# A change to a kernel

A Trainium2 kernel in raw Bass. Each change is traced through the code before it is run; then its result is given, and at the end why.

## The inputs

From the reference program:

~~~python
kernel_name = 'mk_hybrid_d2_jaxref_r8_187ce4'
~~~

The reference program's inputs, by name, type and shape:

~~~text
L0_attn_a_X: float32 [4, 512, 128]
L0_attn_a_Wq: float32 [128, 1024]
L0_attn_a_Wk: float32 [128, 256]
L0_attn_a_Wv: float32 [128, 256]
L0_attn_a_Wpost: float32 [1024, 128]
L0_attn_b_Wq: float32 [128, 256]
L0_attn_b_Wk: float32 [128, 256]
L0_attn_b_Wv: float32 [128, 128]
L0_attn_b_Wo: float32 [128, 128]
L0_attn_b_lambda_q1: float32 [8]
L0_attn_b_lambda_k1: float32 [8]
L0_attn_b_lambda_q2: float32 [8]
L0_attn_b_lambda_k2: float32 [8]
L0_attn_b_gamma: float32 [128]
L0_attn_b_beta: float32 [128]
L0_ffn_W_r: float32 [128, 128]
L0_ffn_W_k: float32 [128, 128]
L0_ffn_W_v: float32 [128, 128]
L0_ffn_mu_r: float32 [128]
L0_ffn_mu_k: float32 [128]
L1_attn_a_cpe1_w: float32 [128, 1, 3]
L1_attn_a_cpe1_b: float32 [128]
L1_attn_a_norm1_g: float32 [128]
L1_attn_a_norm1_b: float32 [128]
L1_attn_a_in_w: float32 [128, 128]
L1_attn_a_in_b: float32 [128]
L1_attn_a_actp_w: float32 [128, 128]
L1_attn_a_actp_b: float32 [128]
L1_attn_a_dwc_w: float32 [128, 1, 3]
L1_attn_a_dwc_b: float32 [128]
L1_attn_a_qk_w: float32 [128, 256]
L1_attn_a_qk_b: float32 [256]
L1_attn_a_lepe_w: float32 [128, 1, 3]
L1_attn_a_lepe_b: float32 [128]
L1_attn_a_out_w: float32 [128, 128]
L1_attn_a_out_b: float32 [128]
L1_attn_a_cpe2_w: float32 [128, 1, 3]
L1_attn_a_cpe2_b: float32 [128]
L1_attn_a_norm2_g: float32 [128]
L1_attn_a_norm2_b: float32 [128]
L1_attn_a_fc1_w: float32 [128, 512]
L1_attn_a_fc1_b: float32 [512]
L1_attn_a_fc2_w: float32 [512, 128]
L1_attn_a_fc2_b: float32 [128]
L1_attn_b_wq_w: float32 [128, 128]
L1_attn_b_wq_b: float32 [128]
L1_attn_b_wk_w: float32 [128, 128]
L1_attn_b_wk_b: float32 [128]
L1_attn_b_wv_w: float32 [128, 128]
L1_attn_b_wv_b: float32 [128]
L1_attn_b_wo_w: float32 [128, 128]
L1_attn_b_wo_b: float32 [128]
L1_ffn_w_router: float32 [128, 8]
L1_ffn_w_gating: float32 [128, 8]
L1_ffn_w_gate: float32 [8, 128, 512]
L1_ffn_w_up: float32 [8, 128, 512]
L1_ffn_w_down: float32 [8, 512, 128]
~~~

## The kernel

This version passes the check below. Parts that the changes do not touch are left out, as marked.

~~~python
from contextlib import ExitStack
import numpy as np
import concourse.bass as bass
from concourse import mybir
P = 128
C = 128
B = 4
T = 512
N = B * T
NT = N // P
TPC = T // P
HH = 4
D8 = 8
DA = 64
NE = 8
FF = 512
FB = FF // P
UNITS = HH * TPC
LEAD_A = 3
LEAD_N = 8
SPLIT8 = 3
ROWS8 = SPLIT8 * SPLIT8 * D8
SHIFT8 = 96
NSH = 2 * HH
EPS = 1e-5
F32 = mybir.dt.float32
BF16 = mybir.dt.bfloat16
ALU = mybir.AluOpType
ACT = mybir.ActivationFunctionType
AX = mybir.AxisListType
W_COLS = [
    ("a_wq", 1024), ("a_wk", 256), ("a_wv", 256), ("a_wpost", 1024),
    ("b_wq", 256), ("b_wk", 256), ("b_wv", 128), ("b_wo", 1024),
    ("c_wq", 128), ("c_wk", 128), ("c_wv", 128), ("c_wo", 512), ("c_vb", 128),
    ("f_wr", 128), ("f_wk", 128), ("f_wv", 128),
    ("m_in", 128), ("m_actp", 128), ("m_qk", 256), ("m_out", 128), ("m_fc1", 512), ("m_fc2", 512),
    ("e_route", 16), ("lam", 4 * D8),
]
K_COLS = [("ident", 128), ("mean", 128), ("rope", 128), ("ropeT", 128), ("block", 128), ("pick", 6)]
V_COLS = [
    "f_mur", "f_muk", "c_qb", "c_kb", "c_ob", "b_gamma", "b_beta",
    "cpe1_w0", "cpe1_w1", "cpe1_w2", "cpe1_b", "n1_g", "n1_b", "in_b", "actp_b",
    "dwc_w0", "dwc_w1", "dwc_w2", "dwc_b", "q_b", "k_b", "lepe_w0", "lepe_w1", "lepe_w2", "lepe_b",
    "out_b", "cpe2_w0", "cpe2_w1", "cpe2_w2", "cpe2_b", "n2_g", "n2_b",
    "fc1_b0", "fc1_b1", "fc1_b2", "fc1_b3", "fc2_b", "odd", "zero", "eps", "tiny",
]
LAMBDA_INIT = 0.8 - 0.6 * float(np.exp(-0.3 * 11))
def offsets(cols):
    at, out = 0, {}
    for name, n in cols:
        out[name] = (at, n)
        at += n
    return out, at
def few(g, n):
    return isinstance(g, int) and g < n
def run_groups(eng, ng, body, head=2, tail=2):
    loops = (ng - head - tail) // 3
    for g in range(head):
        body(g, g % 3, g // 3)
    with eng.Fori(0, loops) as t:
        for q in range(head, head + 3):
            body(3 * t + q, q % 3, t + q // 3)
    for g in range(3 * loops + head, ng):
        body(g, g % 3, g // 3)
def build(nc, x_in, wts, cst, vec, moe_w, stack_const, ident_bf, out):
    wofs, wn = offsets(W_COLS)
    kofs, kn = offsets(K_COLS)
    with ExitStack() as ctx:
        def sb(name, shape, dt=F32):
            return ctx.enter_context(nc.sbuf_tensor(name, shape, dt))
        sems = {}
        def sem(name):
            if name not in sems:
                sems[name] = ctx.enter_context(nc.semaphore(name))
            return sems[name]
        def dram(name, shape, dt):
            return nc.dram_tensor(name, shape, dt, kind="Internal").ap()
# ... lines 78 to 88 left out
        std = sb("std", [P, N])
# ... lines 90 to 98 left out
        osum = sq[:, 0:2 * T].rearrange("p (s t) -> p s t", s=2)
        osum3 = sq[:, 0:3 * T].rearrange("p (s t) -> p s t", s=3)
        n_inv = std[:, 2 * T:3 * T]
        onorm = std[:, 0:2 * T].rearrange("p (s t) -> p s t", s=2)
        maskrow = sq[:, N // 2:N].bitcast(BF16)
        mx = sb("mx", [P, UNITS])
# ... lines 105 to 109 left out
        ps = ctx.enter_context(nc.psum_tensor("ps", [P, 8, T], F32))
        def w(name, a=0, n=None):
            o, full = wofs[name]
            return wsb[:, o + a:o + a + (full - a if n is None else n)]
        def k(name):
            o, n = kofs[name]
            return ksb[:, o:o + n]
        def v(name):
            i = V_COLS.index(name)
            return vsb[:, i:i + 1]
        def ch(t, c):
            return t[:, c * T:(c + 1) * T]
        def bf_view(at, n):
            return arena[:, at:at + n // 2].bitcast(BF16)
# ... lines 124 to 148 left out
        def link(dve, ins):
            dchain[0] += 1
            ins.then_inc(sem("dve_chain"), 1)
            dve.wait_ge(sem("dve_chain"), dchain[0])
        def stage_end(eng, s):
            eng.drain().then_inc(sem("stage_done"), 1)
            eng.wait_ge(sem("stage_done"), 5 * s)
# ... lines 156 to 173 left out
        def ln_act(act, i, dst):
            for c in range(B):
                act.wait_ge(sem("ln_cent"), B * i + c + 1)
                nc.scalar.activation(ch(sq, c), ch(dst, c), ACT.Square).then_inc(sem("ln_sq"), 1)
            for c in range(B):
                act.wait_ge(sem("ln_var"), B * i + c + 1)
                nc.scalar.activation(dev[:, TPC * c:TPC * (c + 1)], bankB[c][:, 0:TPC], ACT.Sqrt, bias=v("eps")) \
                    .then_inc(sem("ln_std"), 1)
# ... lines 182 to 196 left out
        def conv_dve(dve, dst, src, c, center, left, right, bias):
            d, s = ch(dst, c), ch(src, c)
            link(dve, nc.vector.tensor_scalar(d, s, v(center), v(bias), ALU.mult, ALU.add))
            link(dve, nc.vector.scalar_tensor_tensor(d[:, 1:T], s[:, 0:T - 1], v(left), d[:, 1:T], ALU.mult, ALU.add))
            return nc.vector.scalar_tensor_tensor(d[:, 0:T - 1], s[:, 1:T], v(right), d[:, 0:T - 1],
                                                  ALU.mult, ALU.add)
        x_tok = sq[:, :].rearrange("p (t c) -> p t c", t=NT)
        def load_sp(sp):
            sp.dma_start(x_tok, x_in.rearrange("b (t p) c -> p (b t) c", p=P)).then_inc(sem("x_loaded"), 16)
            sp.dma_start(ksb[:, :], cst).then_inc(sem("const_loaded"), 16)
            sp.dma_start(vsb[:, :], vec).then_inc(sem("const_loaded"), 16)
            sp.dma_start(identb[:, :], ident_bf).then_inc(sem("const_loaded"), 16)
            sp.dma_start(wsb[:, :], wts).then_inc(sem("weights_loaded"), 16)
            sp.dma_start(moe[:, :, :, :], moe_w).then_inc(sem("moe_loaded"), 16)
            sp.wait_ge(sem("x_loaded"), 16)
            sp.wait_ge(sem("const_loaded"), 48)
        def load_pe(pe):
            pe.wait_ge(sem("x_loaded"), 16)
            pe.wait_ge(sem("const_loaded"), 48)
            for t in range(NT):
                nc.tensor.transpose(ps[:, t // TPC, (t % TPC) * P:(t % TPC + 1) * P], x_tok[:, t, :],
                                    k("ident")).then_inc(sem("x_turned"), 1)
        def load_act(act):
            for c in range(B):
                act.wait_ge(sem("x_turned"), TPC * (c + 1))
                nc.scalar.activation(ch(x, c), bankA[c], ACT.Copy).then_inc(sem("x_set"), 1)
        NQA, NKA = 8, 2
        NPA = NQA + NKA
        def aproj_pe(pe):
            ln_pe(pe, 0, x)
            pe.wait_ge(sem("weights_loaded"), 16)
            for b in range(B):
                pe.wait_ge(sem("ln_out"), b + 1)
                for j in range(NPA):
# ... lines 231 to 233 left out
                    if n >= 8:
                        pe.wait_ge(sem("a_lo"), n - 7)
                    lhs = w("a_wq", j * P, P) if j < NQA else w("a_wk", (j - NQA) * P, P)
                    nc.tensor.matmul(ps[:, n % 8, :], lhs, ch(xn, b), start=True, stop=True).then_inc(sem("a_proj"), 1)
            for t in range(NT):
                n = NPA * B + t
                if t < 8:
                    pe.wait_ge(sem("a_lo"), n - 7)
                else:
                    pe.wait_ge(sem("a_vset"), t - 7)
                nc.tensor.matmul(ps[:, n % 8, 0:HH * DA], xn[:, t * P:(t + 1) * P], w("a_wv"), start=True,
                                 stop=True).then_inc(sem("a_vproj"), 1)
        def aproj_act(act):
            ln_act(act, 0, xn)
            for n in range(NPA * B):
                act.wait_ge(sem("a_proj"), n + 1)
                if n >= 4:
                    act.wait_ge(sem(f"a_put{n % 4}"), 16 * (n // 4))
                    act.wait_ge(sem("a_lo"), n - 3)
                nc.scalar.activation(parts_out[:, n % 4, 0, :], ps[:, n % 8, :], ACT.Copy).then_inc(sem("a_hi"), 1)
            for t in range(NT):
                act.wait_ge(sem("a_vproj"), t + 1)
                nc.scalar.activation(v_wide[:, t, :], ps[:, (NPA * B + t) % 8, 0:HH * DA],
                                     ACT.Copy).then_inc(sem("a_vset"), 1)
        def aproj_dve(dve):
            ln_dve(dve, 0, x, xn)
            for n in range(NPA * B):
                dve.wait_ge(sem("a_hi"), n + 1)
                if n >= 4:
                    dve.wait_ge(sem(f"pool_put{n % 4}"), 16 * (n // 4))
                nc.vector.tensor_tensor(parts_out[:, n % 4, 1, :], ps[:, n % 8, :], parts_out[:, n % 4, 0, :],
                                        ALU.subtract).then_inc(sem("a_lo"), 1)
        def a_store(eng, part, ready, put):
            for n in range(NPA * B):
                b, j = n // NPA, n % NPA
                eng.wait_ge(sem(ready), n + 1)
                if j < NQA:
                    dst = a_q[HH * b + j // 2, part, :, 2 * (j % 2):2 * (j % 2) + 2, :].rearrange("d h t -> h d t")
                else:
                    g = HH * b + 2 * (j - NQA)
                    dst = a_k[g:g + 2, part, :, :]
                eng.dma_start(dst, parts_out[:, n % 4, part, :]).then_inc(sem(f"{put}{n % 4}"), 16)
        def aproj_sp(sp):
            a_store(sp, 0, "a_hi", "a_put")
            for t in range(NT):
                sp.wait_ge(sem("a_vset"), t + 1)
                b, i = t // TPC, t % TPC
                sp.dma_start(a_v[HH * b:HH * b + HH, :, i, :].rearrange("g p d -> p g d"),
                             v_wide[:, t, :].rearrange("p (g d) -> p g d", g=HH)).then_inc(sem("a_vput"), 16)
            for i in range(4):
                sp.wait_ge(sem(f"a_put{i}"), 16 * NPA * B // 4)
            sp.wait_ge(sem("a_vput"), 16 * NT)
        def aproj_pool(pool):
            for c in range(B):
                pool.wait_ge(sem("ln_out"), c + 1)
                nc.gpsimd.tensor_tensor(ch(x, c), ch(x, c), ch(xn, c), ALU.add).then_inc(sem("x_plus_n"), 1)
            a_store(pool, 1, "a_lo", "pool_put")
            for i in range(4):
                pool.wait_ge(sem(f"pool_put{i}"), 16 * NPA * B // 4)
        NGA = 16
        def aload(sp, g, m):
            s = sem(f"a_got{m}")
            sp.dma_start(st_a[m], a_q[bass.ds(g, 1), 0].rearrange("g d h t -> g d (h t)").broadcast_to([2, DA, HH * T])).then_inc(s, 16)
            sp.dma_start(st_b[m][0:DA], a_q[bass.ds(g, 1), 1].rearrange("g d h t -> (g d) h t")).then_inc(s, 16)
            sp.dma_start(ka[m], a_k[bass.ds(g, 1)].rearrange("g a d t -> (g a d) t")).then_inc(s, 16)
            sp.dma_start(st_c[m][0:DA], a_k[bass.ds(g, 1), 0].rearrange("g d t -> d g t")
                         .broadcast_to([DA, HH, T])).then_inc(s, 16)
            sp.dma_start(va[m][:, :, DA:2 * DA], a_v[bass.ds(g, 1)].rearrange("g p k d -> (g p) k d")).then_inc(s, 16)
        def a_sp(sp):
# ... lines 303 to 306 left out
            aload(sp, 1, 1)
            def body(g, m, o):
                if isinstance(g, int) and g + 2 >= NGA:
                    return
                if not (isinstance(g, int) and g == 0):
                    sp.wait_ge(sem("a_av"), UNITS * g)
                aload(sp, g + 2, (m + 2) % 3)
            run_groups(sp, NGA, body)
            sp.wait_ge(sem("a_sel"), 48)
        def a_pe(pe):
            def pass1(m, u, slot):
                h, i = u // TPC, u % TPC
                q = slice(i * P, (i + 1) * P)
                nc.tensor.matmul(score[slot], st_a[m][:, h, q], ka[m], start=True, stop=False)
                nc.tensor.matmul(score[slot], st_b[m][0:DA, h, q], st_c[m][0:DA, h, :], start=False,
                                 stop=True).then_inc(sem("a_s"), 1)
            def values(g, m, u, first):
                h, i = u // TPC, u % TPC
                pe.wait_ge(sem("a_exp"), UNITS * g + u + 1)
                if i == 0 and not (first and h < 2):
                    pe.wait_ge(sem("a_oset"), HH * g + h - 1)
                o = DA if h % 2 == 0 else 0
                nc.tensor.matmul(o_bank[h % 2], va[m][:, i, o:o + P], pbuf[:, u % 4, :], start=(i == 0),
                                 stop=(i == TPC - 1)).then_inc(sem("a_av"), 1)
            def turn_sums(g, pair):
                pe.wait_ge(sem("a_oset"), HH * g + 2 * pair + 2)
                for i in range(TPC):
                    for j in range(2):
                        last = nc.tensor.matmul(sh_bank[:, 2 * i + j:2 * i + j + 1], osum[:, j, i * P:(i + 1) * P],
                                                k("pick")[:, HH + j:HH + j + 1], start=True, stop=True)
                last.then_inc(sem("a_sums"), 1)
            def spread(g, pair):
                pe.wait_ge(sem("a_rec"), 2 * g + pair + 1)
                for i in range(TPC):
                    for j in range(2):
                        last = nc.tensor.matmul(sh_bank[DA * j:DA * j + DA, i * P:(i + 1) * P],
                                                rsum[:, 2 * i + j:2 * i + j + 1].broadcast_to([P, DA]), k("ident"),
                                                start=True, stop=True)
                last.then_inc(sem("a_spread"), 1)
            def project(g, m, pair, first):
                if pair == 0:
                    pe.wait_ge(sem("a_wset"), g + 1)
                    if not first:
                        pe.wait_ge(sem("a_add"), g)
                pe.wait_ge(sem("a_norm"), HH * g + 2 * pair + 2)
                nc.tensor.matmul(pr_bank, wog[:, m, pair * P:(pair + 1) * P], onorm[:, pair, :],
                                 start=(pair == 0), stop=(pair == 1)).then_inc(sem("a_pr"), 1)
            def turn_shift(g):
                pe.wait_ge(sem("a_shift"), g + 1)
                for i in range(TPC):
                    last = nc.tensor.matmul(sh_bank[0:NSH, i * P:(i + 1) * P], shift[:, i, :, :], identb[:, :],
                                            start=True, stop=True)
                last.then_inc(sem("a_turn"), 1)
            pe.wait_ge(sem("a_got0"), 80)
            for u in range(UNITS + LEAD_A):
# ... lines 362 to 366 left out
                pass1(u // UNITS, u % UNITS, u % 2)
            def body(g, m, o):
                first = isinstance(g, int) and g == 0
                if first:
                    pe.wait_ge(sem("a_sel"), 48)
                    pe.wait_ge(sem("a_ones"), 1)
                for u in range(UNITS):
                    h, i = u // TPC, u % TPC
                    ahead, u1 = 1 + (u + LEAD_A) // UNITS, (u + LEAD_A) % UNITS
                    if not (isinstance(g, int) and g + ahead >= NGA):
                        if u1 == 0:
                            pe.wait_ge(sem(f"a_got{(m + 2) % 3}"), 80 * (o + (m + 2) // 3 + 1))
                        pe.wait_ge(sem("a_max"), UNITS * (g + ahead) + u1 - 1)
                        pass1((m + ahead) % 3, u1, u1 % 2)
                    if i == 0:
                        pe.wait_ge(sem("a_shset"), HH * g + h + 1)
                    if not (first and u < 2):
                        pe.wait_ge(sem("a_exp"), UNITS * g + u - 1)
                    q = slice(i * P, (i + 1) * P)
                    nc.tensor.matmul(tscore[u % 2], ka[m][:, q], st_a[m][:, h, :], start=True, stop=False)
                    nc.tensor.matmul(tscore[u % 2], st_c[m][0:DA + NSH, h, q], st_b[m][0:DA + NSH, h, :],
                                     start=False, stop=True).then_inc(sem("a_t"), 1)
                    if u >= 1:
                        values(g, m, u - 1, first)
                    elif not first:
                        values(g - 1, (m + 2) % 3, UNITS - 1, False)
                    if not first and u == 3:
                        pe.wait_ge(sem("a_shset"), HH * g + HH)
                        turn_sums(g - 1, 1)
                    if not first and u == 5:
                        spread(g - 1, 1)
                    if not first and u == 7:
                        project(g - 1, (m + 2) % 3, 1, first)
                    if u == 11:
                        if first:
                            pe.wait_ge(sem("a_shset"), HH)
                        turn_sums(g, 0)
                    if u == 13:
                        spread(g, 0)
                    if u == 15:
                        project(g, m, 0, first)
                        if not (isinstance(g, int) and g == NGA - 1):
                            turn_shift(g + 1)
# ... lines 410 to 414 left out
        def a_act(act):
            def shifts(g, m):
                act.wait_ge(sem("a_turn"), g + 1)
                for h in range(HH):
                    nc.scalar.activation(st_b[m][DA:DA + NSH, h, :], sh_bank[0:NSH, :], ACT.Copy) \
                        .then_inc(sem("a_shset"), 1)
            shifts(0, 0)
            def copy_out(g, h, first):
                act.wait_ge(sem("a_av"), UNITS * g + TPC * h + TPC)
                if not (first and h < 2):
                    act.wait_ge(sem("a_norm"), HH * g + h - 1)
                nc.scalar.activation(osum[:, h % 2, :], o_bank[h % 2], ACT.Copy).then_inc(sem("a_oset"), 1)
            def body(g, m, o):
                first = isinstance(g, int) and g == 0
                for u in range(UNITS):
                    act.wait_ge(sem("a_t"), UNITS * g + u + 1)
                    if not (first and u < 4):
                        act.wait_ge(sem("a_av"), UNITS * g + u - 3)
                    nc.scalar.activation(pbuf[:, u % 4, :], tscore[u % 2], ACT.Exp, scale=DA ** -0.5) \
                        .then_inc(sem("a_exp"), 1)
                    if u == 1 and not first:
                        copy_out(g - 1, 3, False)
                    if u == 7:
                        copy_out(g, 0, first)
                    if u == 9:
                        copy_out(g, 1, first)
                    if u == 14:
                        copy_out(g, 2, first)
                if not (isinstance(g, int) and g == NGA - 1):
                    shifts(g + 1, (m + 1) % 3)
            run_groups(act, NGA, body)
            copy_out(NGA - 1, 3, False)
        def a_dve(dve):
            def row_max(n, u):
                dve.wait_ge(sem("a_s"), n)
                h, i = u // TPC, u % TPC
                nc.vector.reduce_max(mx[:, i * HH + h:i * HH + h + 1], score[u % 2], AX.X).then_inc(sem("a_max"), 1)
            def negate(n, g):
                dve.wait_ge(sem("a_max"), n)
                m3 = mx[:, :].rearrange("p (i h) -> p i h", i=TPC)
                nc.vector.tensor_scalar(shift[:, :, 0, :], m3, -1.0, None, ALU.mult).then_inc(sem("a_shift_hi"), 1)
                dve.wait_ge(sem("a_shift_hi"), g + 1)
                nc.vector.scalar_tensor_tensor(shift[:, :, 1, :], m3, -1.0, shift[:, :, 0, :], ALU.mult,
                                               ALU.subtract).then_inc(sem("a_shift"), 1)
                dve.wait_ge(sem("a_shift"), g + 1)
            def add(g):
                dve.wait_ge(sem("a_pr"), 2 * g + 2)
                at = (g // HH) * T
                nc.vector.tensor_tensor(x[:, bass.ds(at, T)], x[:, bass.ds(at, T)], pr_bank, ALU.add) \
                    .then_inc(sem("a_add"), 1)
            def recip(g, pair):
                dve.wait_ge(sem("a_sums"), 2 * g + pair + 1)
                nc.vector.reciprocal(rsum[:, 0:2 * TPC], sh_bank[:, 0:2 * TPC]).then_inc(sem("a_rec"), 1)
            def norm(g, pair, first):
                dve.wait_ge(sem("a_spread"), 2 * g + pair + 1)
                if not first:
                    dve.wait_ge(sem("a_pr"), 2 * g + pair - 1)
                for j in range(2):
                    r = slice(DA * j, DA * j + DA)
                    nc.vector.tensor_tensor(onorm[r, pair, :], osum[r, j, :], sh_bank[r, :], ALU.mult) \
                        .then_inc(sem("a_norm"), 1)
            for u in range(UNITS + LEAD_A):
                if u == UNITS:
                    negate(UNITS, 0)
                row_max(u + 1, u % UNITS)
            def body(g, m, o):
                first = isinstance(g, int) and g == 0
                for u in range(UNITS):
                    ahead, u1 = 1 + (u + LEAD_A) // UNITS, (u + LEAD_A) % UNITS
                    if not (isinstance(g, int) and g + ahead >= NGA):
                        row_max(UNITS * (g + ahead) + u1 + 1, u1)
                        if u1 == UNITS - 1:
                            negate(UNITS * (g + 2), g + 1)
                    if not first and u == 4:
                        recip(g - 1, 1)
                    if not first and u == 6:
                        norm(g - 1, 1, isinstance(g, int) and g == 1)
                    if not first and u == 8:
                        add(g - 1)
                    if u == 12:
                        recip(g, 0)
                    if u == 14:
                        norm(g, 0, first)
            run_groups(dve, NGA, body)
            recip(NGA - 1, 1)
            norm(NGA - 1, 1, False)
            add(NGA - 1)
        def a_pool(pool):
            for m in range(3):
                nc.gpsimd.memset(va[m][:, :, 0:DA], 1.0)
                last = nc.gpsimd.memset(va[m][:, :, 2 * DA:3 * DA], 1.0)
            last.then_inc(sem("a_ones"), 1)
            def body(g, m, o):
                if not (isinstance(g, int) and g < 3):
                    pool.wait_ge(sem("a_pr"), 2 * g - 4)
                kv = g % HH
                nc.gpsimd.tensor_copy(wog[:, m, :], wsb[:, bass.ds(kv * (2 * P) + wofs["a_wpost"][0], 2 * P)]) \
                    .then_inc(sem("a_wset"), 1)
            run_groups(pool, NGA, body, 3, 0)
        class Narrow:
            def __init__(self, n, ln, tensors, groups_per_batch, heads, bias, masked, before):
                self.n, self.ln, self.tensors, self.gpb = n, ln, tensors, groups_per_batch
                self.heads, self.bias, self.masked = heads, bias, masked
                self.ng = B * groups_per_batch
                self.before = before
                self.pool_base = 4 * NPA * B if before is None else before.pool_base + 4 * before.np
                self.np = 2 * tensors * B
            def s(self, name):
                return sem(f"n_{name}")
            def base(self, name):
                if self.before is None:
                    return 0
                e = self.before
                if name[:3] == "got":
                    return 96 * len(range(int(name[3]), e.ng, 3))
                if name[:3] == "put":
                    return 32 * (e.np // 4)
                once = {"mask": 1, "maskput": 16, "rows": 96, "ones": 1, "vproj": NT, "vset": NT}
                if name in once:
                    return once[name]
                if name in ("proj", "full", "rest", "mid", "hi", "lo"):
                    return e.np
                return e.ng * {"s": UNITS, "max": UNITS, "t": UNITS, "exp": UNITS, "shset": HH, "av": TPC,
                               "gath": 16, "recput": 16, "recgot": 16}.get(name, 1)
            def proj(self, idx):
                b, j = idx // (2 * self.tensors), idx % (2 * self.tensors)
                kind, tj = ("q", j) if j < self.tensors else ("k", j - self.tensors)
                return b, kind, tj
            def proj_pe(self, pe):
# ... lines 544 to 560 left out
                def middle(idx):
                    act.wait_ge(self.s("rest"), self.base("rest") + idx + 1)
                    nc.scalar.activation(parts_out[:, idx % 4, 1, :], ch(pb[1], idx % 4), ACT.Copy) \
                        .then_inc(self.s("mid"), 1)
# ... lines 565 to 574 left out
            def proj_dve(self, dve):
# ... lines 576 to 586 left out
                for t in range(NT):
                    dve.wait_ge(self.s("vproj"), self.base("vproj") + t + 1)
                    src = ps[:, 6 + t % 2, 0:C]
                    if self.n == "c":
                        nc.vector.tensor_tensor(v_narrow[:, t, :], src, w("c_vb"), ALU.add).then_inc(self.s("vset"), 1)
                    else:
                        nc.vector.tensor_copy(v_narrow[:, t, :], src).then_inc(self.s("vset"), 1)
                if self.masked:
                    dve.wait_ge(sem("ln_out"), B * self.ln + B)
                    nc.vector.tensor_scalar(maskrow[0:1, :], xn[0:1, :], 0.0, -3e38, ALU.is_equal, ALU.mult) \
                        .then_inc(self.s("mask"), 1)
                else:
                    nc.vector.memset(maskrow[0:1, :], 0.0).then_inc(self.s("mask"), 1)
                    lam = w("lam").rearrange("p (a d) -> p a d", a=4)
# ... lines 601 to 612 left out
            def proj_sp(self, sp):
                for idx in range(self.np):
                    b, kind, tj = self.proj(idx)
                    dst = n_q if kind == "q" else n_k
                    g = self.gpb * b + HH * tj
                    for part, ready in ((0, "hi"), (1, "mid")):
# ... lines 619 to 632 left out
            def proj_pool(self, pool):
                for m in range(3):
                    last = nc.gpsimd.memset(vn[m][:, :, :, :], 1.0)
                if not self.masked:
                    for c in range(B):
                        last = nc.gpsimd.memset(ch(acc_narrow, c), 0.0)
                last.then_inc(self.s("ones"), 1)
                for idx in range(self.np):
                    pool.wait_ge(self.s("mid"), self.base("mid") + idx + 1)
                    pool.wait_ge(sem(f"pool_put{idx % 4}"), self.pool_base + 16 * (idx // 4))
                    nc.gpsimd.tensor_tensor(parts_out[:, idx % 4, 2, :], ch(pb[1], idx % 4), parts_out[:, idx % 4, 1, :],
                                            ALU.subtract).then_inc(self.s("lo"), 1)
                    b, kind, tj = self.proj(idx)
                    dst = n_q if kind == "q" else n_k
                    g = self.gpb * b + HH * tj
                    pool.wait_ge(self.s("lo"), self.base("lo") + idx + 1)
# ... lines 649 to 665 left out
            def invert(self, sp, g, m):
                sp.wait_ge(self.s("oset"), self.base("oset") + g + 1)
                sp.dma_start(rsum, osum3[D8:P:32, m, :]) \
                    .then_inc(self.s("gath"), 16)
                sp.wait_ge(self.s("rec"), self.base("rec") + g + 1)
                sp.dma_start(n_rec.rearrange("j (c k) -> (j c) k", k=UNITS), rsum).then_inc(self.s("recput"), 16)
                sp.wait_ge(self.s("recput"), self.base("recput") + 16 * (g + 1))
                sp.dma_start(n_inv, n_rec.unsqueeze(1).broadcast_to([HH, P // HH, T])).then_inc(self.s("recgot"), 16)
            def main_sp(self, sp):
                self.load(sp, 0, 0)
                self.load(sp, 1, 1)
                def body(g, m, o):
                    if not (isinstance(g, int) and g + 2 >= self.ng):
                        if not few(g, 1):
                            sp.wait_ge(self.s("t"), self.base("t") + UNITS * g)
                        self.load(sp, g + 2, (m + 2) % 3)
                    if not few(g, 1):
                        self.invert(sp, g - 1, (m + 2) % 3)
                run_groups(sp, self.ng, body)
                self.invert(sp, self.ng - 1, (self.ng - 1) % 3)
            def main_pe(self, pe):
                def pass1(m, u):
                    i, h = u // HH, u % HH
                    nc.tensor.matmul(n_score[(m + u) % 3], st_a[m][0:ROWS8 + 2, h, i * P:(i + 1) * P],
                                     st_c[m][0:ROWS8 + 2, h, :], start=True, stop=True).then_inc(self.s("s"), 1)
                def values(g, m, i, first):
                    pe.wait_ge(self.s("exp"), self.base("exp") + UNITS * g + HH * (i + 1))
                    if i == 0:
                        pe.wait_ge(self.s("vst"), self.base("vst") + g + 1)
                        if not first:
                            pe.wait_ge(self.s("oset"), self.base("oset") + g)
                    for h in range(HH):
                        last = nc.tensor.matmul(n_o[32 * h:32 * h + 32, :], vn[m][:, i, h, :],
                                                pbuf[:, HH * (i % 2) + h, :], start=(i == 0), stop=(i == TPC - 1))
                    last.then_inc(self.s("av"), 1)
                def project(g, m):
                    pe.wait_ge(self.s("norm"), self.base("norm") + g + 1)
                    nc.tensor.matmul(n_x, wog[:, m, 0:P], onorm[:, 0, :], start=True, stop=True) \
                        .then_inc(self.s("pr"), 1)
                def turn_shift(g):
                    pe.wait_ge(self.s("shift"), self.base("shift") + g + 1)
                    for i in range(TPC):
                        last = nc.tensor.matmul(n_x[0:NSH, i * P:(i + 1) * P], shift[:, i, :, :], identb[:, :],
                                                start=True, stop=True)
                    last.then_inc(self.s("turn"), 1)
                pe.wait_ge(self.s("got0"), self.base("got0") + 96)
                for u in range(UNITS + LEAD_N):
                    if u >= 3:
                        pe.wait_ge(self.s("max"), self.base("max") + u - 2)
                    if u == UNITS:
                        turn_shift(0)
                        pe.wait_ge(self.s("got1"), self.base("got1") + 96)
                    pass1(u // UNITS, u % UNITS)
                def body(g, m, o):
                    first = isinstance(g, int) and g == 0
                    for u in range(UNITS):
                        i, h = u // HH, u % HH
                        ahead, u1 = 1 + (u + LEAD_N) // UNITS, (u + LEAD_N) % UNITS
                        if not (isinstance(g, int) and g + ahead >= self.ng):
                            if u1 == 0:
                                got = f"got{(m + 2) % 3}"
                                pe.wait_ge(self.s(got), self.base(got) + 96 * (o + (m + 2) // 3 + 1))
                            pe.wait_ge(self.s("max"), self.base("max") + UNITS * (g + ahead) + u1 - 2)
                            pass1((m + ahead) % 3, u1)
                        if i == 0:
                            pe.wait_ge(self.s("shset"), self.base("shset") + HH * g + h + 1)
                        if not (first and u < 3):
                            pe.wait_ge(self.s("exp"), self.base("exp") + UNITS * g + u - 2)
                        nc.tensor.matmul(n_tscore[(m + u) % 3], st_c[m][0:SHIFT8 + NSH, h, i * P:(i + 1) * P],
                                         st_a[m][0:SHIFT8 + NSH, h, :], start=True, stop=True).then_inc(self.s("t"), 1)
                        if u == 1 and not first:
                            values(g - 1, (m + 2) % 3, TPC - 1, False)
                        if h == 2 and i >= 1:
                            values(g, m, i - 1, first)
                        if u == 5 and not few(g, 2):
                            project(g - 2, (m + 1) % 3)
                        if u == 10 and not (isinstance(g, int) and g == self.ng - 1):
                            if not few(g, 2):
                                pe.wait_ge(self.s("add"), self.base("add") + g - 1)
                            turn_shift(g + 1)
                run_groups(pe, self.ng, body, 3)
                n = self.ng
                values(n - 1, (n - 1) % 3, TPC - 1, False)
                project(n - 2, (n - 2) % 3)
                pe.wait_ge(self.s("add"), self.base("add") + n - 1)
                project(n - 1, (n - 1) % 3)
            def main_act(self, act):
                def shift_row(g, m, h):
                    act.wait_ge(self.s("turn"), self.base("turn") + g + 1)
                    nc.scalar.activation(st_a[m][SHIFT8:SHIFT8 + NSH, h, :], n_x[0:NSH, :], ACT.Copy) \
                        .then_inc(self.s("shset"), 1)
                for h in range(HH):
                    shift_row(0, 0, h)
                def copy_out(g, m):
                    act.wait_ge(self.s("av"), self.base("av") + TPC * g + TPC)
                    if not few(g, 3):
                        act.wait_ge(self.s("norm"), self.base("norm") + g - 2)
                    nc.scalar.activation(osum3[:, m, :], n_o, ACT.Copy).then_inc(self.s("oset"), 1)
                def body(g, m, o):
                    first = isinstance(g, int) and g == 0
                    for u in range(UNITS):
                        act.wait_ge(self.s("t"), self.base("t") + UNITS * g + u + 1)
                        if u % HH == 0 and not (first and u < 2 * HH):
                            act.wait_ge(self.s("av"), self.base("av") + TPC * g + u // HH - 1)
                        nc.scalar.activation(pbuf[:, u % 8, :], n_tscore[(m + u) % 3], ACT.Exp, scale=D8 ** -0.5) \
                            .then_inc(self.s("exp"), 1)
                        if u == 3 and not first:
                            copy_out(g - 1, (m + 2) % 3)
                        if u in (11, 12) and not (isinstance(g, int) and g == self.ng - 1):
                            for h in (0, 1) if u == 11 else (2, 3):
                                shift_row(g + 1, (m + 1) % 3, h)
                run_groups(act, self.ng, body, 4)
                copy_out(self.ng - 1, (self.ng - 1) % 3)
            def main_dve(self, dve):
                def row_max(n, m, u):
                    dve.wait_ge(self.s("s"), self.base("s") + n)
                    nc.vector.reduce_max(mx[:, u:u + 1], n_score[(m + u) % 3], AX.X).then_inc(self.s("max"), 1)
                def negate(n, g):
                    dve.wait_ge(self.s("max"), self.base("max") + n)
                    m3 = mx[:, :].rearrange("p (i h) -> p i h", i=TPC)
                    nc.vector.tensor_scalar(shift[:, :, 0, :], m3, -1.0, None, ALU.mult).then_inc(self.s("shift_hi"), 1)
                    dve.wait_ge(self.s("shift_hi"), self.base("shift_hi") + g + 1)
                    nc.vector.scalar_tensor_tensor(shift[:, :, 1, :], m3, -1.0, shift[:, :, 0, :], ALU.mult,
                                                   ALU.subtract).then_inc(self.s("shift"), 1)
                    dve.wait_ge(self.s("shift"), self.base("shift") + g + 1)
                def recip(g):
                    dve.wait_ge(self.s("gath"), self.base("gath") + 16 * (g + 1))
                    nc.vector.reciprocal(rsum, rsum).then_inc(self.s("rec"), 1)
                def norm(g, m, first):
                    dve.wait_ge(self.s("recgot"), self.base("recgot") + 16 * (g + 1))
                    if not first:
                        dve.wait_ge(self.s("pr"), self.base("pr") + g)
                    nc.vector.tensor_tensor(onorm[:, 0, :], osum3[:, m, :], n_inv, ALU.mult) \
                        .then_inc(self.s("norm"), 1)
                def add(g):
                    dve.wait_ge(self.s("pr"), self.base("pr") + g + 1)
                    at = (g // self.gpb) * T
                    dst = x if self.masked else acc_narrow
                    nc.vector.tensor_tensor(dst[:, bass.ds(at, T)], dst[:, bass.ds(at, T)], n_x, ALU.add) \
                        .then_inc(self.s("add"), 1)
                for u in range(UNITS + LEAD_N):
                    if u == UNITS:
                        negate(UNITS, 0)
                    row_max(u + 1, u // UNITS, u % UNITS)
                def body(g, m, o):
                    first = isinstance(g, int) and g == 0
                    for u in range(UNITS):
                        ahead, u1 = 1 + (u + LEAD_N) // UNITS, (u + LEAD_N) % UNITS
                        if not (isinstance(g, int) and g + ahead >= self.ng):
                            row_max(UNITS * (g + ahead) + u1 + 1, (m + ahead) % 3, u1)
                            if u1 == UNITS - 1:
                                negate(UNITS * (g + 2), g + 1)
                        if u == 3 and not few(g, 2):
                            norm(g - 2, (m + 1) % 3, isinstance(g, int) and g == 2)
                        if u == 7 and not few(g, 2):
                            add(g - 2)
                        if u == 8 and not first:
                            recip(g - 1)
                run_groups(dve, self.ng, body, 3)
                n = self.ng
                norm(n - 2, (n - 2) % 3, False)
                add(n - 2)
                recip(n - 1)
                norm(n - 1, (n - 1) % 3, False)
                add(n - 1)
            def main_pool(self, pool):
                def body(g, m, o):
                    b = g // self.gpb
                    gb = g % self.gpb
                    if not (isinstance(g, int) and g < 3):
                        pool.wait_ge(self.s("pr"), self.base("pr") + g - 2)
                    vt = ub[0]
                    if self.masked:
                        src = vt[:, bass.ds(b * T + gb * (HH * D8), (TPC - 1) * C + HH * D8)]
                        for i in range(TPC):
                            nc.gpsimd.tensor_copy(vn[m][:, i, :, 0:D8],
                                                  src[:, i * C:i * C + HH * D8].rearrange("p (h d) -> p h d", h=HH))
                    else:
                        src = vt[:, bass.ds(b * T + gb * (2 * D8), (TPC - 1) * C + 2 * D8)]
                        for i in range(TPC):
                            for s2 in range(2):
                                nc.gpsimd.tensor_copy(
                                    vn[m][:, i, :, 0:D8].rearrange("p (h s) d -> p h s d", s=2)[:, :, s2, :],
                                    src[:, i * C:i * C + 2 * D8].rearrange("p (h d) -> p h d", h=2))
                    nc.gpsimd.tensor_copy(wog[:, m, 0:P], wsb[:, bass.ds(gb * P + wofs[f"{self.n}_wo"][0], P)]) \
                        .then_inc(self.s("vst"), 1)
                run_groups(pool, self.ng, body, 3, 0)
        att_b = Narrow("b", 2, 2, 8, 2, {"q": "zero", "k": "zero"}, False, None)
        att_c = Narrow("c", 9, 1, 4, 4, {"q": "c_qb", "k": "c_kb"}, True, att_b)
        def bnorm_dve(dve):
            ln_dve(dve, 3, acc_narrow, pb[0], "b_gamma", "b_beta")
            for c in range(B):
                dve.wait_ge(sem("ln_out"), B * 3 + c + 1)
                nc.vector.tensor_tensor(ch(x, c), ch(x, c), ch(pb[0], c), ALU.add).then_inc(sem("bnorm_add"), 1)
        def mix_pe(pe, r, i):
            ln_pe(pe, i, x)
            for c in range(B):
                pe.wait_ge(sem("mix_r_in"), B * r + c + 1)
                nc.tensor.matmul(bankA[c], w("f_wr"), ch(tmp[0], c), start=True, stop=True).then_inc(sem("mix_r"), 1)
                pe.wait_ge(sem("mix_k_in"), B * r + c + 1)
                nc.tensor.matmul(bankB[c], w("f_wk"), ch(tmp[1], c), start=True, stop=True).then_inc(sem("mix_k"), 1)
            for c in range(B):
                pe.wait_ge(sem("mix_sq"), B * r + c + 1)
                nc.tensor.matmul(bankB[c], w("f_wv"), ch(tmp[3], c), start=True, stop=True).then_inc(sem("mix_v"), 1)
        def mix_act(act, r, i):
            ln_act(act, i, xn)
            for c in range(B):
                act.wait_ge(sem("mix_r"), B * r + c + 1)
                nc.scalar.activation(ch(tmp[2], c), bankA[c], ACT.Sigmoid).then_inc(sem("mix_sig"), 1)
                act.wait_ge(sem("mix_k"), B * r + c + 1)
                nc.scalar.activation(ch(tmp[3], c), bankB[c], ACT.Relu).then_inc(sem("mix_relu"), 1)
                act.wait_ge(sem("mix_relu"), B * r + c + 1)
                nc.scalar.activation(ch(tmp[3], c), ch(tmp[3], c), ACT.Square).then_inc(sem("mix_sq"), 1)
        def mix_dve(dve, r, i):
            ln_dve(dve, i, x, xn)
            for j, mu in enumerate(("f_mur", "f_muk")):
                link(dve, nc.vector.tensor_scalar(small[:, 24 + j:25 + j], v(mu), -1.0, 1.0, ALU.mult, ALU.add))
            for c in range(B):
                dve.wait_ge(sem("ln_out"), B * i + c + 1)
                for j, (mu, name) in enumerate((("f_mur", "mix_r_in"), ("f_muk", "mix_k_in"))):
# ... lines 886 to 895 left out
        EQ, EK = ub
        KF = pb[0]
        TOK = pb[1]
        KT = [parts_out[:, 2 * j:2 * j + 2, :, :].rearrange("p a b t -> p (a b t)").bitcast(F32)[:, 0:T]
              for j in range(2)]
        mats = osum[:, 0, :]
        kvs = osum[:, 1, :]
        rkv = onorm[:, 0, :]
        def sub(t, c):
            return t[:, c * P:(c + 1) * P]
# ... lines 906 to 946 left out
            def fc2(n):
                c, f = n // FB, n % FB
                pe.wait_ge(sem("l_gelu"), n + 1)
                nc.tensor.matmul(bankB[c], w("m_fc2", f * P, P), pbuf[:, n % 8, :], start=(f == 0),
                                 stop=(f == FB - 1)).then_inc(sem("l_fc2"), 1)
# ... lines 952 to 1060 left out
        NU = NE * FB
        def moe_pe(pe, r, i):
# ... lines 1063 to 1070 left out
            with pe.Fori(0, B) as c:
                cc = c + B * r
                def weights(e):
                    if e == 0:
                        pe.wait_ge(sem("e_cwc"), cc + 1)
                    else:
                        pe.wait_ge(sem("e_xs"), cc * NE + e)
                    for j in range(TPC):
                        last = nc.tensor.matmul(w_bank[:, j * P:(j + 1) * P],
                                                cwc[:, j * NE + e:j * NE + e + 1].broadcast_to([P, P]), k("ident"),
                                                start=True, stop=True)
                    last.then_inc(sem("e_w"), 1)
                def down(n):
                    e, f = n // FB, n % FB
                    pe.wait_ge(sem("e_hid"), cc * NU + n + 1)
                    nc.tensor.matmul(y_bank, moe[:, 2, e, f * P:(f + 1) * P], hid[n % 4], start=(n == 0),
                                     stop=(n == NU - 1)).then_inc(sem("e_down"), 1)
# ... lines 1088 to 1137 left out
                def scaled(e):
                    dve.wait_ge(sem("e_w"), cc * NE + e + 1)
                    nc.vector.tensor_tensor(xs[e % 2], xn[:, at], w_bank, ALU.mult).then_inc(sem("e_xs"), 1)
# ... lines 1141 to 1153 left out
        def out_pe(pe):
            for t in range(NT):
                nc.tensor.transpose(ps[:, t // TPC, (t % TPC) * P:(t % TPC + 1) * P], x[:, t * P:(t + 1) * P],
                                    k("ident")).then_inc(sem("y_turned"), 1)
        def out_act(act):
            for c in range(B):
                act.wait_ge(sem("y_turned"), TPC * (c + 1))
                nc.scalar.activation(ch(sq, c), bankA[c], ACT.Copy).then_inc(sem("y_set"), 1)
        def out_sp(sp):
            for c in range(B):
                sp.wait_ge(sem("y_set"), c + 1)
                sp.dma_start(out[c].rearrange("(t p) c -> p t c", p=P),
                             ch(sq, c).rearrange("p (t c) -> p t c", t=TPC)).then_inc(sem("y_out"), 16)
            sp.wait_ge(sem("y_out"), 16 * B)
# ... lines 1168 to 1243 left out
        def _(dve):
# ... lines 1245 to 1266 left out
            for c in range(B):
                dve.wait_ge(att_c.s("add"), att_c.base("add") + att_c.ng)
                nc.vector.tensor_scalar(ch(x, c), ch(x, c), v("c_ob"), None, ALU.add).then_inc(sem("c_bias"), 1)
            stage_end(dve, 12)
# ... lines 1271 to 1322 left out
def kernel(**inputs):
# ... lines 1324 to 1328 left out
    def narrow(wt, tensors):
        return wt.reshape(C, tensors, 4, HH, D8).transpose(0, 1, 2, 4, 3).reshape(C, -1)
    def narrow_vec(b):
        return b.reshape(4, HH, D8).transpose(0, 2, 1).reshape(-1)
    def out_rows(wt, groups, per_head):
        o = np.zeros((P, groups, C), np.float32)
        for g in range(groups):
            for j in range(HH):
                hd = (HH * g + j) // per_head
                o[32 * j:32 * j + D8, g] = wt[hd * D8:(hd + 1) * D8]
        return o.reshape(P, -1)
# ... lines 1340 to 1379 left out
    aps = [nc.dram_tensor(n, t.shape, mybir.dt.from_np(t.dtype), kind="ExternalInput").ap() for n, t in arrays.items()]
    out = nc.dram_tensor("out", (B, T, C), F32, kind="ExternalOutput").ap()
# ... lines 1382 to 1385 left out
~~~

## The check

Each version is built for the chip and then run in the instruction-level simulator with its race detector on. The run must end, and the outputs must be finite and agree with the reference within bounds. A version can fail by a data race, a semaphore race, a deadlock, NaN or inf, wrong values, a read of memory that it has not written, or a refusal by the build. The simulator fills memory that was never written with NaN and refuses most reads of bytes that still belong to an earlier tile.

## Change 1, to the kernel above

~~~diff
--- before.py
+++ after.py
@@ -18,6 +18,7 @@
 UNITS = HH * TPC
 LEAD_A = 3
 LEAD_N = 8
+RECIP_AT, PROJECT_AT, ADD_AT, TURN_AT = 9, 7, 10, 12
 SPLIT8 = 3
 ROWS8 = SPLIT8 * SPLIT8 * D8
 SHIFT8 = 96
@@ -737,9 +738,9 @@
                             values(g - 1, (m + 2) % 3, TPC - 1, False)
                         if h == 2 and i >= 1:
                             values(g, m, i - 1, first)
-                        if u == 5 and not few(g, 2):
+                        if u == PROJECT_AT and not few(g, 2):
                             project(g - 2, (m + 1) % 3)
-                        if u == 10 and not (isinstance(g, int) and g == self.ng - 1):
+                        if u == TURN_AT and not (isinstance(g, int) and g == self.ng - 1):
                             if not few(g, 2):
                                 pe.wait_ge(self.s("add"), self.base("add") + g - 1)
                             turn_shift(g + 1)
@@ -771,8 +772,8 @@
                             .then_inc(self.s("exp"), 1)
                         if u == 3 and not first:
                             copy_out(g - 1, (m + 2) % 3)
-                        if u in (11, 12) and not (isinstance(g, int) and g == self.ng - 1):
-                            for h in (0, 1) if u == 11 else (2, 3):
+                        if u in (TURN_AT + 1, TURN_AT + 2) and not (isinstance(g, int) and g == self.ng - 1):
+                            for h in (0, 1) if u == TURN_AT + 1 else (2, 3):
                                 shift_row(g + 1, (m + 1) % 3, h)
                 run_groups(act, self.ng, body, 4)
                 copy_out(self.ng - 1, (self.ng - 1) % 3)
@@ -791,12 +792,6 @@
                 def recip(g):
                     dve.wait_ge(self.s("gath"), self.base("gath") + 16 * (g + 1))
                     nc.vector.reciprocal(rsum, rsum).then_inc(self.s("rec"), 1)
-                def norm(g, m, first):
-                    dve.wait_ge(self.s("recgot"), self.base("recgot") + 16 * (g + 1))
-                    if not first:
-                        dve.wait_ge(self.s("pr"), self.base("pr") + g)
-                    nc.vector.tensor_tensor(onorm[:, 0, :], osum3[:, m, :], n_inv, ALU.mult) \
-                        .then_inc(self.s("norm"), 1)
                 def add(g):
                     dve.wait_ge(self.s("pr"), self.base("pr") + g + 1)
                     at = (g // self.gpb) * T
@@ -815,25 +810,24 @@
                             row_max(UNITS * (g + ahead) + u1 + 1, (m + ahead) % 3, u1)
                             if u1 == UNITS - 1:
                                 negate(UNITS * (g + 2), g + 1)
-                        if u == 3 and not few(g, 2):
-                            norm(g - 2, (m + 1) % 3, isinstance(g, int) and g == 2)
-                        if u == 7 and not few(g, 2):
+                        if u == RECIP_AT and not first:
+                            recip(g - 1)
+                        if u == ADD_AT and not few(g, 2):
                             add(g - 2)
-                        if u == 8 and not first:
-                            recip(g - 1)
                 run_groups(dve, self.ng, body, 3)
-                n = self.ng
-                norm(n - 2, (n - 2) % 3, False)
-                add(n - 2)
-                recip(n - 1)
-                norm(n - 1, (n - 1) % 3, False)
-                add(n - 1)
+                add(self.ng - 2)
+                recip(self.ng - 1)
+                add(self.ng - 1)
             def main_pool(self, pool):
-                def body(g, m, o):
+                def norm(g, m, first):
+                    pool.wait_ge(self.s("recgot"), self.base("recgot") + 16 * (g + 1))
+                    if not first:
+                        pool.wait_ge(self.s("pr"), self.base("pr") + g)
+                    nc.gpsimd.tensor_tensor(onorm[:, 0, :], osum3[:, m, :], n_inv, ALU.mult) \
+                        .then_inc(self.s("norm"), 1)
+                def operands(g, m):
                     b = g // self.gpb
                     gb = g % self.gpb
-                    if not (isinstance(g, int) and g < 3):
-                        pool.wait_ge(self.s("pr"), self.base("pr") + g - 2)
                     vt = ub[0]
                     if self.masked:
                         src = vt[:, bass.ds(b * T + gb * (HH * D8), (TPC - 1) * C + HH * D8)]
@@ -849,7 +843,17 @@
                                     src[:, i * C:i * C + 2 * D8].rearrange("p (h d) -> p h d", h=2))
                     nc.gpsimd.tensor_copy(wog[:, m, 0:P], wsb[:, bass.ds(gb * P + wofs[f"{self.n}_wo"][0], P)]) \
                         .then_inc(self.s("vst"), 1)
-                run_groups(pool, self.ng, body, 3, 0)
+                operands(0, 0)
+                def body(g, m, o):
+                    if not few(g, 2):
+                        norm(g - 2, (m + 1) % 3, few(g, 3))
+                    if not (isinstance(g, int) and g == self.ng - 1):
+                        if not few(g, 2):
+                            pool.wait_ge(self.s("pr"), self.base("pr") + g - 1)
+                        operands(g + 1, (m + 1) % 3)
+                run_groups(pool, self.ng, body, 3)
+                for g in (self.ng - 2, self.ng - 1):
+                    norm(g, g % 3, False)
         att_b = Narrow("b", 2, 2, 8, 2, {"q": "zero", "k": "zero"}, False, None)
         att_c = Narrow("c", 9, 1, 4, 4, {"q": "c_qb", "k": "c_kb"}, True, att_b)
         def bnorm_dve(dve):
~~~

### Trace

1. Hunks in order.
- New constants `RECIP_AT, PROJECT_AT, ADD_AT, TURN_AT = 9, 7, 10, 12`.
- PE: `project(g - 2)` moves from u=5 to u=7 and `turn_shift(g + 1)` from u=10 to u=12. Both write PSUM `n_x`.
- ACT: `shift_row` moves from u=11, 12 to u=13, 14. It reads `n_x`, writes `st_a` and increments `shset`.
- DVE: `norm` is removed. The order of `recip` and `add` becomes 9 then 10; it was `add` at 7 and `recip` at 8. The tail becomes add, recip, add.
- Pool: gains `norm` (reads `osum3` and `n_inv`, writes `onorm`, increments `norm`). The copies into `vn` and `wog` become `operands`, issued one group ahead.

2. Is the new Pool instruction legal? `onorm` and `n_inv` are views of `std`, and `osum3` is a view of `sq`. The Trainium skill's GPSIMD page forbids PSUM operands, but none of these is PSUM: `std` comes from `sb("std", [P, N])`, and `sq` is used as a DMA target in `load_sp`. An elementwise multiply works per partition, so the Q7 cores exchange nothing here. Legal.

3. Can `operands(g + 1)` overwrite live data? Slot (m+1)%3 was last used by group g-2. Body g waits `pr >= base + g - 1`, which counts projects 0..g-2. `values(g-2)` precedes project(g-2) on PE, whose matmuls complete in order. Groups 0, 1 and 2 fill fresh slots. The last call is operands(ng-1), from body ng-2. Closed by that `pr` wait.

4. Is there a deadlock? Pool body g waits recgot 16*(g-1), from invert(g-2) in SP body g-1. That invert needs recip(g-2), at DVE group g-1 u=9, and copy_out(g-2), at ACT group g-1 u=3. Project(g-2) at PE group g u=7 then releases `pr`, and operands(g+1) follow before `values(g+1, 0)` at u=6 of the next group. At u=12 PE waits add = g-1, and DVE add(g-2) at u=10 needs project(g-2) at u=7. DVE's `row_max` at u=9 and 10 needs pass1 at those units, already issued on PE. No cycle appears.

5. What did the removed DVE block order? Old `norm` on DVE waited for `recgot` and read `n_inv` before `recip(g-1)` on the same queue. `invert(g-1)` relies on this: SP waits `oset`, `rec` and `recput` but never `recgot` or `norm`, then rewrites `n_rec` and `n_inv`. So the question is whether recip(g-1) still follows norm(g-2).

6. A middle trip, g=10. PE project(8) at u=7 waits `norm` = 9. PE pass1 at u=8 and u=9 comes after it in queue order. DVE `row_max` at u=8 and 9 waits `s` from those matmuls, and recip(9) at u=9 stands after that row_max. So norm(8) is complete before recip(9), and invert(9) cannot overwrite `n_inv` early. First trips: at g=1 there is no earlier norm, and g=2 is ordered the same way. The body is safe in the middle through this indirect path.

7. The end for att_b: ng = 4*8 = 32. With head 3 and tail 2, loops = 27//3 = 9, so g=30 and g=31 are Python integers. At g=30, u=8 gives ahead = 1 + 16//16 = 2, and 30+2 >= 32 skips both pass1 and row_max. The last row_max is u=7, whose pass1 is emitted before `if u == PROJECT_AT` in the same unit. DVE therefore reaches recip(29) with no edge from project(28), hence none from norm(28).

8. Does any other wait supply the edge? Recip(29) waits gath from invert(29). That waits oset = 30, from copy_out(29) at ACT group 30 u=3, which waits t of u=3 and `norm >= 28`, i.e. norms 0..27. PE up to u=3 waits shset for group 30, from turn_shift(30) in group 29 after add = 28, i.e. add(27). SP skips its `t` wait at g=30 because g+2 >= 32. `add(28)`, which would bring project(28), is at u=10, after recip at u=9. None covers norm(28), nor even its wait on recgot(28).

9. Consequence: invert(29) may write `n_inv` while Pool's norm(28) reads it. The Trainium skill's DMA page says two DMAs on the same queue are not ordered without the completion semaphore. Two recgot increments could also be in flight together, a secondary semaphore hazard. At g=31, recip(30) is unordered with norm(29) in the same way, because that body has no row_max at all.

10. `n_x` at the end: body g=31 skips the `TURN_AT` block and its `add` wait. Tail `project(30)` waits `norm` = 31 only. Norm(30) follows recip(30) at u=9, while add(29) reads `n_x` at u=10, later on DVE. Formerly DVE norm(30) came after add(29). Now nothing orders project(30)'s PE write of `n_x` against add(29)'s read of it. The wait `add >= n - 1` stands only before project(31). This is a second gap, in PSUM.

11. Shift rows: project(g-1) at u=7 of the next group follows PE's four `shset` waits at u=0..3, so ACT's reads of `n_x` at u=13 and 14 are ordered. That place closes. `load` is partly left out, but its lines belong to other slots and cannot supply a wait inside the printed `invert`.

12. Weighing: steps 7 to 9 show `n_inv` reused without order at g=30 of att_b, and step 10 shows `n_x` unordered in the tail. The missing edges hold on every schedule, although the timing may often come out right. The `n_inv` pair is met first, ahead of the recgot hazard that follows from it. The forecast is that the race detector reports a data race.

Verdict before the run: it fails with a data race (chance of passing: 6 in 100).

### Result

The version failed with a data race.

~~~text
RaceCondition: Single-core race (core 0)
WRITE(std) without proper synchronization with prior op READ(std) which is Pool instruction #418, but this WRITE is only synchronized with Pool instructions through #417. The current op is SDMA packets on HWDGE queue of SP (qSPDynamicHW) engines 0,1,2,3 (#465 on engine 0).
Prior Instruction I-1307 :  PL TensorTensor wait:S[n_pr]>=28 out=[dt.float32@std_set:[[2048, 128], [1, 512]]] in=[dt.float32@sq_set+512:[[2048, 128], [1, 512]], dt.float32@std_set+1024:[[2048, 128], [1, 512]]] op=AluOpType.mult  update:S[n_norm]++1
Current Instruction I-548 :  SP DMACopy wait:S[n_recput]>=480 out=[dt.float32@std_set+1024:[[2048, 128], [1, 1], [1, 512]]] in=[dt.float32@n_rec_set:[[512, 4], [0, 32], [1, 512]]] queue=qSPDynamicHW mode=Copy oob_is_err=True cce_op=AluOpType.bypass single_packet=False ant_dge_precooked=False  update:S[n_recgot]+=16
~~~

## Trying a fix

Steps 7 to 9 found this: Pool #418 (I-1307, `n_pr` >= 28) is norm(28), and I-548 (`n_recput` >= 480) is invert(29), both at std+1024, `n_inv`. Before `n_rec`, SP needs norm(g-1), which implies recgot. Step 10's `n_x` gap needs add(n-3) before project(n-2).

~~~diff
--- before.py
+++ after.py
@@ -670,4 +670,6 @@
                     .then_inc(self.s("gath"), 16)
                 sp.wait_ge(self.s("rec"), self.base("rec") + g + 1)
+                if not few(g, 1):
+                    sp.wait_ge(self.s("norm"), self.base("norm") + g)
                 sp.dma_start(n_rec.rearrange("j (c k) -> (j c) k", k=UNITS), rsum).then_inc(self.s("recput"), 16)
                 sp.wait_ge(self.s("recput"), self.base("recput") + 16 * (g + 1))
@@ -748,4 +750,5 @@
                 n = self.ng
                 values(n - 1, (n - 1) % 3, TPC - 1, False)
+                pe.wait_ge(self.s("add"), self.base("add") + n - 2)
                 project(n - 2, (n - 2) % 3)
                 pe.wait_ge(self.s("add"), self.base("add") + n - 1)
~~~

The `norm` wait orders norm(g-1), and the broadcast it waited for, before both rewrites in every group. The tail `add` wait counts adds 0 to n-3. The new risk is a deadlock, but norm(g-1) needs only invert(g-1) and project(g-2), and add(n-3) needs project(n-3) and recip(n-2), whose gather precedes the new SP wait. Neither closes a cycle. What remains is a fault hidden in att_c or in left-out lines, so a pass is likely. Chance of passing: 88 in 100.

The patched version passed the check.

The run confirms that no race is reported once both waits stand; the patched version was not run on a chip. The `norm` wait cures the `std` fault. For invert(ng - 3) and invert(ng - 2) it also holds back the `n_rec` write until the previous group's norm is done, though that write needs only the older broadcast to have landed; in the other groups `rec` already implied that norm. The `add` hunk was not tested alone, so the `n_x` gap rests on the code. `norm` stays on Pool.

## Why change 1 failed

The deciding rule comes from the code: an overwrite of bytes that another engine reads needs a wait chain back to the last read or to a later compute instruction of the reading engine, or to a drain behind it. Before the change, `norm` stood ahead of `recip` on DVE, so `rec` implied that the older norm was done; moving `norm` to Pool removed that, and no other wait replaces it for recip(29) and recip(30). Engines run independently by the Trainium skill's overview, so a chip can lose the data too if Pool is late; not run.

The trace in hindsight. Step 8 decided it, with step 7: both put the gap at recip(29) against norm(28).

False in step 8: "`norm >= 28`, i.e. norms 0..27". copy_out(29) waits base + g - 2 = 27, so norms 0..26. Norm(27) is covered instead through add(27), so the conclusion stands.

The result settles the `n_inv` pair. The recgot overlap of step 9 is not named by the message; the patched version's `norm` wait closes it.

Step 10's second fault, project(30) writing `n_x` with no order against add(29), follows from the code, but no run reported it. The patched version waits `add` >= 30 before project(30). Step 11's brief remark on `load` rested on left-out lines. That remark is wrong to say "partly left out": the whole definition of `load` is left out and only its calls are printed, so what the trace says of its lines and slots cannot be checked.

To carry over. When an instruction moves to another engine, list what its old queue order guaranteed to later waits, and check that each order still needed has a wait path in every group, including the last ones, where look-ahead work is skipped.
